# A change to a kernel

A Trainium2 kernel in Tile for eight cores. Each change is traced through the code before it is run; then its result is given, and at the end why.

## The inputs

From the reference program:

~~~python
kernel_name = 'mk_flamingo_gated_d1_seqx_r4_cf50c5'
~~~

The reference program's inputs, by name, type and shape, before any split over the cores:

~~~text
x: bfloat16 [8, 256, 512]
ctx_2048: bfloat16 [8, 256, 512]
g_xattn: bfloat16 [1]
g_ffn: bfloat16 [1]
L0_xattn_Wq: bfloat16 [512, 512]
L0_xattn_Wk: bfloat16 [128, 512]
L0_xattn_Wv: bfloat16 [128, 512]
L0_xattn_Wfc: bfloat16 [512, 512]
L0_xattn_bfc: bfloat16 [512]
L0_ffn_router_weight: bfloat16 [8, 512]
L0_ffn_sh_gate: bfloat16 [2048, 512]
L0_ffn_sh_up: bfloat16 [2048, 512]
L0_ffn_sh_down: bfloat16 [512, 2048]
L0_ffn_r_gate: bfloat16 [256, 512]
L0_ffn_r_up: bfloat16 [256, 512]
L0_ffn_r_down: bfloat16 [512, 256]
~~~

## The kernel

This version passes the check below.

~~~python
from concourse import mybir
from concourse.masks import make_identity
from concourse.replica_groups import get_cc_xor_peer_info
BF = mybir.dt.bfloat16
F32 = mybir.dt.float32
I32 = mybir.dt.int32
AF = mybir.ActivationFunctionType
OP = mybir.AluOpType
AX = mybir.AxisListType
ALL = ("core_a", "core_b", "hbm")
SHIFT, OFF = 0.28, (-64.0, 60.0)
PAD = 12
S_LO, S_HI = 1e-32, 1e34
def input_shard_spec():
    return {
        "x": (ALL, None, None),
        "ctx_2048": (ALL, None, None),
        "L0_xattn_Wfc": (ALL, None),
        "L0_ffn_sh_gate": (ALL, None),
        "L0_ffn_sh_up": (ALL, None),
        "L0_ffn_sh_down": (None, ALL),
        "L0_ffn_r_gate": (ALL, None),
        "L0_ffn_r_up": (ALL, None),
        "L0_ffn_r_down": (ALL, None),
    }
def kernel(tc, ins, outs):
    nc = tc.nc
    out = outs[0]
    from contextlib import ExitStack
    PE, ACT, DVE, POOL = mybir.EngineType.PE, mybir.EngineType.Activation, mybir.EngineType.DVE, mybir.EngineType.Pool
    with ExitStack() as ctx:
        cst = ctx.enter_context(tc.sbuf_pool(name="cst", bufs=1))
        wk = ctx.enter_context(tc.sbuf_pool(name="wk", bufs=2))
        ps = ctx.enter_context(tc.psum_pool(name="ps", bufs=1))
        def T(shape, dt, name):
            return cst.tile(shape, dt, name=name)
        def bank(tag, shape, dt=F32, bufs=1):
            return ps.tile(list(shape), dt, name=tag, tag=tag, bufs=bufs)
        SC = lambda shape=(128, 2, 512), dt=F32: bank("sc", shape, dt, bufs=2)
        GU = lambda shape=(128, 512), dt=F32: bank("gu", shape, dt, bufs=2)
        M = lambda shape=(128, 512), dt=F32: bank("m", shape, dt)
        DN = lambda shape=(128, 512), dt=F32: bank("dn", shape, dt)
        cs = lambda c: slice(c * 128, (c + 1) * 128)
        ctx.enter_context(tc.manual_schedule(engines={PE, ACT, DVE, POOL}))
        x_sb = T([128, 2, 512], BF, "x_sb")
        ctx_sb = T([128, 2, 512], BF, "ctx_sb")
        wk_sb = T([128, 512], BF, "wk_sb")
        wv_sb = T([128, 512], BF, "wv_sb")
        wq_sb = T([128, 4, 512], BF, "wq_sb")
        fc_sb = T([64, 512], BF, "fc_sb")
        g_sb = T([128, 2, 512], BF, "g_sb")
        u_sb = T([128, 2, 512], BF, "u_sb")
        d_sb = T([128, 4, 256], BF, "d_sb")
        rg_sb = T([32, 512], BF, "rg_sb")
        ru_sb = T([32, 512], BF, "ru_sb")
        rd_sb = T([64, 256], BF, "rd_sb")
        rt_sb = T([8, 512], BF, "rt_sb")
        bfc_sb = T([128, 512], BF, "bfc_sb")
        gx_sb = T([128, 2], BF, "gx_sb")
        xv = ins["x"][0].rearrange("(t p) d -> p t d", p=128)
        wqv = ins["L0_xattn_Wq"].rearrange("(b p) d -> p b d", p=128)
        gv = ins["L0_ffn_sh_gate"].rearrange("(b p) d -> p b d", p=128)
        uv = ins["L0_ffn_sh_up"].rearrange("(b p) d -> p b d", p=128)
        sp, aq = nc.sync.dma_start, nc.scalar.dma_start
        sp(out=x_sb[:, 0], in_=xv[:, 0])
        aq(out=wq_sb[:, 0:2], in_=wqv[:, 0:2])
        sp(out=wk_sb[:], in_=ins["L0_xattn_Wk"][:, :])
        aq(out=ctx_sb[:], in_=ins["ctx_2048"][0].rearrange("(t p) d -> p t d", p=128))
        sp(out=x_sb[:, 1], in_=xv[:, 1])
        sp(out=fc_sb[:], in_=ins["L0_xattn_Wfc"][:, :])
        sp(out=rg_sb[:], in_=ins["L0_ffn_r_gate"][:, :])
        sp(out=ru_sb[:], in_=ins["L0_ffn_r_up"][:, :])
        sp(out=g_sb[:, 0], in_=gv[:, 0])
        sp(out=u_sb[:, 0], in_=uv[:, 0])
        sp(out=wq_sb[:, 2:4], in_=wqv[:, 2:4])
        sp(out=wv_sb[:], in_=ins["L0_xattn_Wv"][:, :])
        sp(out=gx_sb[:, 0:1], in_=ins["g_xattn"][:].partition_broadcast(128))
        sp(out=gx_sb[:, 1:2], in_=ins["g_ffn"][:].partition_broadcast(128))
        sp(out=g_sb[:, 1], in_=gv[:, 1])
        sp(out=u_sb[:, 1], in_=uv[:, 1])
        sp(out=d_sb[:], in_=ins["L0_ffn_sh_down"].rearrange("(b p) d -> p b d", p=128))
        sp(out=rd_sb[:], in_=ins["L0_ffn_r_down"][:, :])
        sp(out=rt_sb[:], in_=ins["L0_ffn_router_weight"][:, :])
        sp(out=bfc_sb[:], in_=ins["L0_xattn_bfc"][:].partition_broadcast(128))
        wz = T([128, 512], BF, "wz")
        nc.vector.memset(wz[:].bitcast(F32), 0.0)
        mhalf = T([128, 1], F32, "mhalf")
        nc.vector.memset(mhalf[:], -0.5)
        warm = T([128, 1], F32, "warm")
        nc.scalar.activation(warm[:], mhalf[:], AF.Exp)
        ones = T([128, 128], BF, "ones")
        nc.gpsimd.memset(ones[:], 1.0)
        ident = T([128, 128], BF, "ident")
        make_identity(nc, ident[:])
        va = T([128, 2, 8, 17], BF, "va")
        nc.gpsimd.memset(va[:], 1.0)
        par = T([128, 2], F32, "par")
        for r in range(2):
            nc.vector.tensor_reduce(par[:, r:r + 1], ident[:].rearrange("p (j e) -> p j e", e=32)[:, :, 16 * r:16 * r + 16], axis=AX.XY, op=OP.add)
        qm, km = T([128, 1], BF, "qm"), T([128, 1], BF, "km")
        for m_, o in zip((qm, km), OFF):
            nc.vector.memset(m_[64:65, :], o)
        wqT = T([128, 4, 4, 128], BF, "wqT")
        wkT = T([128, 4, 128], BF, "wkT")
        wvT = T([128, 4, 128], BF, "wvT")
        V, A, G = nc.vector.tensor_copy, nc.scalar.copy, nc.gpsimd.tensor_copy
        def ln_stats(src, tagp):
            st = wk.tile([128, 6], F32, name=tagp + "st")
            nc.vector.bn_stats(st[:], src)
            return ln_rest(st, tagp)
        def ln_rest(st, tagp):
            mv = wk.tile([128, 2], F32, name=tagp + "mv")
            nc.vector.bn_aggr(mv[:], st[:])
            ve = wk.tile([128, 1], F32, name=tagp + "ve")
            nc.vector.tensor_scalar(ve[:], mv[:, 1:2], 1e-5, None, op0=OP.add)
            rs = wk.tile([128, 1], F32, name=tagp + "rs")
            nc.gpsimd.tensor_tensor(rs[:], ve[:], mhalf[:], op=OP.pow)
            return mv, rs
        def ln_apply(dst, src, mv, rs):
            nc.vector.tensor_scalar(dst, src, mv[:, 0:1], rs[:], op0=OP.subtract, op1=OP.mult)
        ctxT = T([128, 4, 256], BF, "ctxT")
        xn = T([128, 2, 512], BF, "xn")
        xnT = T([128, 2, 4, 128], BF, "xnT")
        kT = T([128, 2, 256], BF, "kT")
        qT = T([128, 2, 512], BF, "qT")
        def wq_T(b, pt):
            for c in range(4):
                nc.tensor.transpose(pt[:, c, :], wq_sb[:, b, cs(c)], ident[:])
        def wq_cp(b, pt, cp):
            cp(wqT[:, :, :, 32 * b:32 * b + 32].rearrange("p c h (g d) -> p c g h d", d=16),
               pt[:].rearrange("p c (g h d) -> p c g h d", g=2, d=16))
        def T4(pt, src, cols=4):
            for c in range(cols):
                nc.tensor.transpose(pt[:, c, :], src[:, cs(c)], ident[:])
        LO, HI, FULL = slice(0, 64), slice(64, 128), slice(0, 128)
        def q_mm(t, rr, pq, hhs=range(4)):
            for hh in hhs:
                for c in range(4):
                    nc.tensor.matmul(pq[rr, cs(hh % (pq.shape[1] // 128))], wqT[:, c, hh, rr], xnT[:, t, c, :], start=(c == 0), stop=(c == 3))
        def q_cp(t, rr, pq, cp, c=slice(0, 512)):
            cp(qT[rr, t, c], pq[rr, c] if pq.shape[1] == 512 else pq[rr, :])
        def k_mm(pk, kt):
            for c in range(4):
                nc.tensor.matmul(pk[:, cs(kt)], wkT[:, c, :], ctxT[:, c, cs(kt)], start=(c == 0), stop=(c == 3))
        def k_cp(pk, r, kt):
            nc.vector.tensor_scalar(kT[:, r, cs(kt)], pk[:, cs(kt)], par[:, r:r + 1], None, op0=OP.mult)
        def heat(tile_, n):
            for _ in range(n):
                nc.tensor.matmul(tile_, ones[:], wz[:, 0:tile_.shape[-1]], start=True, stop=True)
        P = [T([128, 2, 2, 2, 4, 128], BF, f"P{s}") for s in range(2)]
        at = [T([128, 512], BF, f"at{t}") for t in range(2)]
        aT = [T([128, 4, 128], BF, f"aT{t}") for t in range(2)]
        den = T([128, 4, 16], F32, "den")
        def p2_tile(t, s, k, mT=None):
            kt, r2 = k // 2, k % 2
            sc = SC()
            for i in range(2):
                r = slice(64 * s + 32 * i, 64 * s + 32 * i + 32)
                nc.tensor.matmul(sc[:, i, :], kT[r, r2, cs(kt)], qT[r, t, :], start=True, stop=(mT is None))
                if mT is not None:
                    nc.tensor.matmul(sc[:, i, :], mT[0][r, r2, :], mT[1][r], start=False, stop=True)
            nc.scalar.activation(P[s][:, kt, r2].rearrange("p i h q -> p (i h q)"), sc[:].rearrange("p i n -> p (i n)"), AF.Exp,
                                 scale=0.25, bias=cb[:] if mT is None else 0.0)
        def quad(t, k):
            kt, r2 = k // 2, k % 2
            sc = [SC(), SC()]
            for s in range(2):
                for i in range(2):
                    r = slice(64 * s + 32 * i, 64 * s + 32 * i + 32)
                    nc.tensor.matmul(sc[s][:, i, :], kT[r, r2, cs(kt)], qT[r, t, :], start=True, stop=True)
            for s in range(2):
                nc.scalar.activation(P[s][:, kt, r2].rearrange("p i h q -> p (i h q)"), sc[s][:].rearrange("p i n -> p (i n)"), AF.Exp, scale=0.25, bias=cb[:])
        def av(t, s, pool=None):
            po = (pool or M)([128, 16, 17])
            for kt, r2 in ((0, 0), (0, 1), (1, 0), (1, 1)):
                for i in range(2):
                    for hh in range(4):
                        j = 2 * i + r2
                        nc.tensor.matmul(po[:, 4 * j + hh, :], P[s][:, kt, r2, i, hh, :], va[:, kt, 4 * s + j, :],
                                         start=(kt == 0 and j == 0 and hh == 0), stop=(kt == 1 and j == 3 and hh == 3))
            rc = den[:, 2 * t + s, :].rearrange("p (h o) -> p h o", o=1)
            nc.vector.reciprocal(rc, po[:, :, 16:17])
            nc.vector.tensor_tensor(at[t][:, s * 256:(s + 1) * 256].rearrange("p (h d) -> p h d", d=16),
                                    po[:, :, 0:16], rc.broadcast_to([128, 16, 16]), op=OP.mult)
        def at_T(t, s, pool, cp):
            pa = pool([128, 2, 128], BF)
            T4(pa, at[t][:, s * 256:(s + 1) * 256], 2)
            cp(aT[t][:, 2 * s:2 * s + 2, :], pa[:])
        pA = T([128, 512], BF, "pA")
        pB = T([128, 1024], BF, "pB")
        pC = T([128, 1024], BF, "pC")
        pD = T([128, 1152], BF, "pD")
        aA = T([128, 8, 512], BF, "aA")
        aB = T([128, 8, 1024], BF, "aB")
        aC = T([128, 8, 1024], BF, "aC")
        aD = T([128, 8, 1152], BF, "aD")
        rtT = T([128, 4, 8], BF, "rtT")
        def tr(groups, cps, pool=None):
            pt = (pool or GU)([128, sum(n * len(srcs) for _, srcs, n in groups)], BF)
            o = 0
            for _, srcs, n in groups:
                for sap in srcs:
                    nc.tensor.transpose(pt[:, o:o + n], sap, ident[0:n, 0:n])
                    o += n
            o = 0
            for (dst, srcs, n), cp in zip(groups, cps):
                if cp is not None:
                    cp(dst, pt[:, o:o + n * len(srcs)])
                o += n * len(srcs)
        def send(a, p):
            with tc.collective(replica_groups=[list(range(8))], shared_outs=[a[:]], sems=1) as cc:
                inc = cc.remote_dma_broadcast_einops(a[:], p[:], remote_sem=cc.sems[0], repeat="R p f -> S p R f")
                cc.wait_inc(cc.sems[0], inc, acquire=[a[:]])
        bufs = [(aA, pA), (aB, pB), (aC, pC), (aD, pD)]
        wide = ExitStack()
        cc = wide.enter_context(tc.collective(replica_groups=[list(range(8))], shared_outs=[a[:] for a, _ in bufs], sems=len(bufs)))
        def put(i):
            a, p = bufs[i]
            inc = cc.remote_dma_broadcast_einops(a[:], p[:], remote_sem=cc.sems[i], repeat="R p f -> S p R f")
            assert inc == 16
        def take(i):
            cc.wait_inc(cc.sems[i], 16, acquire=[bufs[i][0][:]])
        C4 = lambda t_: [t_[:, cs(c)] for c in range(4)]
        cv = lambda a, o, c, n: a[:, :, o:o + c * n].rearrange("p r (c n) -> p r c n", c=c)
        fcw = cv(aA, 0, 4, 64)
        rgw, ruw = cv(aA, 256, 4, 32), cv(aA, 384, 4, 32)
        gw = [cv(aB, 0, 4, 128), cv(aC, 0, 4, 128)]
        uw = [cv(aB, 512, 4, 128), cv(aC, 512, 4, 128)]
        dw = aD[:, :, 0:1024]
        rdw = cv(aD, 1024, 2, 64)
        rgp = T([128, 2, 4, 128], BF, "rgp")
        rup = T([128, 2, 4, 128], BF, "rup")
        x1 = T([128, 2, 512], F32, "x1")
        xn2T = T([128, 2, 4, 128], BF, "xn2T")
        tg = T([128, 2], F32, "tg")
        tgh = T([128, 1], F32, "tgh")
        bt = T([128, 512], F32, "bt")
        xb = T([128, 2, 512], F32, "xb")
        def fc_mm(t, s, pf):
            for h in range(2):
                for c in (2 * s, 2 * s + 1):
                    nc.tensor.matmul(pf[h][:], aT[t][:, c, :], fcw[:, 4 * h:4 * h + 4, c, :], start=(c == 0), stop=(c == 3))
        def chain1(t, pf):
            st = wk.tile([128, 2, 6], F32, name="l2st")
            hc = [slice(256 * h, 256 * h + 256) for h in range(2)]
            for h in range(2):
                nc.vector.scalar_tensor_tensor(x1[:, t, hc[h]], pf[h][:].rearrange("p r n -> p (r n)"), tg[:, 0:1], xb[:, t, hc[h]], op0=OP.mult, op1=OP.add)
            for h in range(2):
                nc.vector.bn_stats(st[:, h, :], x1[:, t, hc[h]])
            return ln_rest(st, "l2")
        def chain2(t, ln, mid=None):
            mv, rs = ln
            xc = wk.tile([128, 512], BF, name="xc")
            nc.vector.tensor_scalar(xc[:], x1[:, t, :], mv[:, 0:1], None, op0=OP.subtract)
            if mid is not None:
                mid()
            xn2 = wk.tile([128, 512], BF, name="xn2")
            nc.vector.tensor_scalar(xn2[:], xc[:], rs[:], None, op0=OP.mult)
            return xn2
        def chain3(t, xn2, pool, cp=V):
            pa = pool([128, 4, 128], BF)
            T4(pa, xn2)
            cp(xn2T[:, t], pa[:])
        ys = [T([128, 8, 512], BF, f"ys{t}") for t in range(2)]
        CUTS = [(0, 256), (256, 384), (384, 512)]
        yh = [T([128, 8, 256], BF, f"yh{i}") for i in range(2)]
        hs = [[T([128, 2, 128], BF, f"h{t}{k}") for k in range(9)] for t in range(2)]
        cw = [T([128, 1], F32, f"cw{t}") for t in range(2)]
        rhs = lambda t, c: xn2T[:, t, c, :]
        def router(t):
            pl = M([128, 8])
            for c in range(4):
                nc.tensor.matmul(pl[:], rhs(t, c), rtT[:, c, :], start=(c == 0), stop=(c == 3))
            top = wk.tile([128, 8], F32, name="top")
            nc.vector.max(top[:], pl[:])
            nt = wk.tile([128, 1], F32, name="nt")
            nc.vector.tensor_scalar(nt[:], top[:, 0:1], -1.0, None, op0=OP.mult)
            e2 = wk.tile([128, 2], F32, name="e2")
            sm = wk.tile([128, 1], F32, name="sm")
            nc.scalar.activation(e2[:], top[:, 0:2], AF.Exp, bias=nt[:], accum_out=sm[:])
            def rest():
                rs = wk.tile([128, 1], F32, name="rsm")
                nc.vector.reciprocal(rs[:], sm[:])
                w2 = wk.tile([128, 2], F32, name="w2")
                nc.vector.tensor_scalar(w2[:], e2[:], rs[:], None, op0=OP.mult)
                nc.vector.tensor_reduce(cw[t][:], w2[:], axis=AX.X, op=OP.add)
                nc.vector.tensor_tensor(cw[t][:], cw[t][:], tgh[:], op=OP.mult)
            return rest
        def gu(t, k, pg, mid=None, early=False):
            if k == 0:
                ws = [lambda c, w=w, q=q: w[:, q, c, :] for w in (rgp, rup) for q in range(2)]
            else:
                b, rp = (k - 1) // 4, (k - 1) % 4
                ws = [lambda c, w=w[b], r=2 * rp + i: w[:, r, c, :] for w in (gw, uw) for i in range(2)]
            th = wk.tile([128, 2, 128], F32, name="th", bufs=3)
            for n, w in enumerate(ws):
                if n == 2:
                    if early:
                        nc.scalar.activation(th[:], pg[:, 0:2, :], AF.Tanh, scale=0.5)
                    if mid is not None:
                        mid()
                for c in range(4):
                    nc.tensor.matmul(pg[:, n, :], w(c), rhs(t, c), start=(c == 0), stop=(c == 3))
            if not early:
                nc.scalar.activation(th[:], pg[:, 0:2, :], AF.Tanh, scale=0.5)
            return th, pg
        def gu2(t, k, st):
            th, pg = st
            a = wk.tile([128, 2, 128], F32, name="sa", bufs=3)
            nc.vector.scalar_tensor_tensor(a[:], th[:], 1.0, pg[:, 0:2, :], op0=OP.add, op1=OP.mult)
            nc.vector.tensor_tensor(hs[t][k][:], a[:], pg[:, 2:4, :], op=OP.mult)
        x1r = [T([128, 512], F32, f"x1r{t}") for t in range(2)]
        def dn_r(t, pd):
            for q in range(2):
                nc.tensor.matmul(pd[:], hs[t][0][:, q, :], rdw[:, :, q, :], start=(q == 0), stop=(q == 1))
        def dn_e(t, pd):
            nc.vector.scalar_tensor_tensor(x1r[t][:], pd[:].rearrange("p r n -> p (r n)"), cw[t][:], x1[:, t, :], op0=OP.mult, op1=OP.add)
        def dn_s(t, k, pd):
            b, rp = (k - 1) // 4, (k - 1) % 4
            for i in range(2):
                nc.tensor.matmul(pd[:], hs[t][k][:, i, :], dw[:, 2 * rp + i, b * 512:(b + 1) * 512],
                                 start=(k == 1 and i == 0), stop=(k == 8 and i == 1))
        def dn_h(k, cut, pd):
            b, rp = (k - 1) // 4, (k - 1) % 4
            for i in range(2):
                nc.tensor.matmul(pd[:], hs[1][k][:, i, :], dw[:, 2 * rp + i, b * 512 + cut[0]:b * 512 + cut[1]],
                                 start=(k == 1 and i == 0), stop=(k == 8 and i == 1))
        def y_h(i, pd):
            b, e = CUTS[i]
            y = T([128, e - b], BF, f"yo{i}")
            nc.vector.scalar_tensor_tensor(y[:], pd[:], tgh[:], x1r[1][:, b:e], op0=OP.mult, op1=OP.add)
            return y
        def end_h(ysrc):
            n = len(CUTS)
            with tc.collective(replica_groups=[list(range(8))], shared_outs=[y[:] for y in yh], sems=n) as cc:
                for arm in tc.SwitchCoreId([POOL], n=128):
                    rank = arm.logical % 8
                    peer = get_cc_xor_peer_info(arm.logical, rank, node_id_4=arm.node_id_4)
                    for i, (b, e) in enumerate(CUTS):
                        o = b % 256
                        cc.remote_dma(yh[b // 256][:, rank, o:o + e - b], ysrc[i][:], remote_sem=cc.sems[i], pid=peer.peer_pid,
                                      routing_id=peer.peer_routing_id, dma_engine_mask=peer.peer_dma_mask)
                    if rank == 0:
                        inc = sum(bin(get_cc_xor_peer_info(arm.logical + r, r, node_id_4=arm.node_id_4).peer_dma_mask).count("1")
                                  for r in range(8))
                        for i, (b, e) in enumerate(CUTS):
                            cc.wait_inc(cc.sems[i], inc, acquire=[yh[b // 256][:]])
            for i in range(2):
                nc.sync.dma_start(out=out[:, 128:256, i * 256:(i + 1) * 256].rearrange("r p d -> p r d"), in_=yh[i][:])
        def end(t, pd):
            y = T([128, 512], BF, f"y{t}")
            nc.vector.scalar_tensor_tensor(y[:], pd[:], tgh[:], x1r[t][:], op0=OP.mult, op1=OP.add)
            send(ys[t], y)
            nc.sync.dma_start(out=out[:, t * 128:(t + 1) * 128, :].rearrange("r p d -> p r d"), in_=ys[t][:])
        G4 = (128, 4, 128)
        B4 = ([128, 4, 128], BF)
        hot = DN()
        heat(hot[:], 7)
        ln0 = ln_stats(x_sb[:, 0, :], "l1")
        q0, q1 = GU(*B4), GU(*B4)
        wq_T(0, q0)
        wq_T(1, q1)
        wq_cp(1, q1, A)
        ln_apply(xn[:, 0, :], x_sb[:, 0, :], *ln0)
        wq_cp(0, q0, V)
        px = M(*B4)
        T4(px, xn[:, 0, :])
        V(xnT[:, 0], px[:])
        pc = SC(*B4)
        T4(pc, ctx_sb[:, 0])
        A(ctxT[:, :, cs(0)], pc[:])
        pw = DN(*B4)
        T4(pw, wk_sb)
        V(wkT[:], pw[:])
        pc = SC(*B4)
        T4(pc, ctx_sb[:, 1])
        pqa, pqb = GU((128, 256)), M((128, 256))
        q_mm(0, LO, pqa, (0, 1))
        nc.vector.tensor_reduce(qm[LO, :], pqa[LO, :], axis=AX.X, op=OP.max, apply_absolute_value=True)
        q_cp(0, LO, pqa, A, slice(0, 256))
        pk = DN((128, 256))
        k_mm(pk, 0)
        nc.vector.tensor_reduce(km[LO, :], pk[LO, 0:128], axis=AX.X, op=OP.max, apply_absolute_value=True)
        k_cp(pk, 0, 0)
        q_mm(0, LO, pqb, (2, 3))
        q_cp(0, LO, pqb, A, slice(256, 512))
        A(ctxT[:, :, cs(1)], pc[:])
        pcb = SC((128, 1))
        nc.tensor.matmul(pcb[:], qm[0:65, :].broadcast_to([65, 128]), km[0:65, :], start=True, stop=True)
        cb = T([128, 1], F32, "cb")
        nc.vector.tensor_scalar(cb[:], pcb[:], -SHIFT / 16, 0.0, op0=OP.mult, op1=OP.min)
        k_cp(pk, 1, 0)
        q2, q3 = GU(*B4), GU(*B4)
        wq_T(2, q2)
        nc.scalar.activation(tg[:], gx_sb[:], AF.Tanh)
        p2_tile(0, 0, 0)
        wq_T(3, q3)
        wq_cp(2, q2, V)
        k_mm(pk, 1)
        p2_tile(0, 0, 1)
        wq_cp(3, q3, V)
        k_cp(pk, 0, 1)
        k_cp(pk, 1, 1)
        st1 = wk.tile([128, 6], F32, name="l1st")
        nc.vector.bn_stats(st1[:], x_sb[:, 1, :])
        pq = GU()
        q_mm(0, HI, pq, (0, 1))
        p2_tile(0, 0, 2)
        ln1 = ln_rest(st1, "l1")
        q_mm(0, HI, pq, (2, 3))
        q_cp(0, HI, pq, V)
        p2_tile(0, 0, 3)
        ln_apply(xn[:, 1, :], x_sb[:, 1, :], *ln1)
        ptA = M((128, 512), BF)
        tr([(pA[:, 0:256], C4(fc_sb), 64), (pA[:, 256:512], C4(rg_sb) + C4(ru_sb), 32)], [None, None], lambda *a: ptA)
        V(pA[:], ptA[:])
        put(0)
        nc.gpsimd.tensor_scalar(tgh[:], tg[:, 1:2], 0.5, None, op0=OP.mult)
        nc.gpsimd.tensor_scalar(bt[:], bfc_sb[:], tg[:, 0:1], None, op0=OP.mult)
        nc.gpsimd.tensor_tensor(xb[:, 0, :], x_sb[:, 0, :], bt[:], op=OP.add)
        p2_tile(0, 1, 0)
        pt = GU(*B4)
        T4(pt, wv_sb)
        V(wvT[:], pt[:])
        px = DN(*B4)
        T4(px, xn[:, 1, :])
        V(xnT[:, 1], px[:])
        p2_tile(0, 1, 1)
        pv = GU([128, 2, 128])
        for kt in range(2):
            for c in range(4):
                nc.tensor.matmul(pv[:, kt, :], ctxT[:, c, cs(kt)], wvT[:, c, :], start=(c == 0), stop=(c == 3))
        V(va[:, :, :, 0:16], pv[:].rearrange("p k (g d) -> p k g d", d=16))
        p2_tile(0, 1, 2)
        ptb = M([128, 1024], BF)
        tr([(pB[:], C4(g_sb[:, 0]) + C4(u_sb[:, 0]), 128)], [V], lambda *a: ptb)
        take(0)
        put(1)
        p2_tile(0, 1, 3)
        av(0, 0, DN)
        av(0, 1, GU)
        for q in range(2):
            nc.gpsimd.tensor_copy(rgp[:, q].rearrange("p c (r n) -> p r c n", r=4), rgw[:, 4 * q:4 * q + 4])
            nc.gpsimd.tensor_copy(rup[:, q].rearrange("p c (r n) -> p r c n", r=4), ruw[:, 4 * q:4 * q + 4])
        at_T(0, 0, M, A)
        pq = GU()
        q_mm(1, FULL, pq, (0, 1))
        q_cp(1, FULL, pq, A, slice(0, 256))
        pf0 = DN((128, 4, 64)), M((128, 4, 64))
        at_T(0, 1, GU, V)
        fc_mm(0, 0, pf0)
        fc_mm(0, 1, pf0)
        q_mm(1, FULL, pq, (2, 3))
        q_cp(1, FULL, pq, A, slice(256, 512))
        ln = chain1(0, pf0)
        ptc = GU([128, 1024], BF)
        tr([(pC[:], C4(g_sb[:, 1]) + C4(u_sb[:, 1]), 128)], [None], lambda *a: ptc)
        quad(1, 0)
        ptd = GU([128, 1024], BF)
        tr([(pD[:, 0:1024], [d_sb[:, o, cs(b)] for b in range(2) for o in range(4)], 128)], [None], lambda *a: ptd)
        pte = M([128, 160], BF)
        tr([(pD[:, 1024:1152], [rd_sb[:, cs(c)] for c in range(2)], 64), (rtT[:].rearrange("p c n -> p (c n)"), C4(rt_sb), 8)], [None, None], lambda *a: pte)
        xn2 = chain2(0, ln)
        V(pC[:], ptc[:])
        put(2)
        chain3(0, xn2, DN)
        quad(1, 1)
        V(pD[:, 0:1024], ptd[:])
        V(pD[:, 1024:1152], pte[:, 0:128])
        V(rtT[:].rearrange("p c n -> p (c n)"), pte[:, 128:160])
        put(3)
        nc.gpsimd.tensor_tensor(xb[:, 1, :], x_sb[:, 1, :], bt[:], op=OP.add)
        for y in yh:
            nc.gpsimd.memset(y[:].bitcast(F32), 0.0)
        take(1)
        take(2)
        s0 = gu(0, 0, GU(G4))
        rest0 = router(0)
        s1 = gu(0, 1, GU(G4), lambda: quad(1, 2))
        gu2(0, 0, s0)
        rest0()
        s0 = gu(0, 2, M(G4))
        gu2(0, 1, s1)
        s1 = gu(0, 3, DN(G4), lambda: quad(1, 3))
        gu2(0, 2, s0)
        s0 = gu(0, 4, GU(G4))
        gu2(0, 3, s1)
        s1 = gu(0, 5, GU(G4), lambda: (av(1, 0), av(1, 1, SC)), True)
        gu2(0, 4, s0)
        at_T(1, 0, M, A)
        s0 = gu(0, 6, SC(G4), lambda: at_T(1, 1, SC, A))
        gu2(0, 5, s1)
        mm = T([128, 2], F32, "mm")
        nc.vector.tensor_reduce(mm[:, 0:1], den[:], axis=AX.XY, op=OP.max)
        nc.vector.tensor_reduce(mm[:, 1:2], den[:], axis=AX.XY, op=OP.min)
        pf1 = M((128, 4, 64)), DN((128, 4, 64))
        fc_mm(1, 0, pf1)
        fc_mm(1, 1, pf1)
        s1 = gu(0, 7, SC(G4))
        ln = chain1(1, pf1)
        b0 = T([128, 1], F32, "b0")
        bad = T([128, 1], BF, "bad")
        flag = T([1, 1], I32, "flag")
        def verdict():
            nc.vector.tensor_scalar(b0[:], mm[:, 0:1], 1.0 / S_LO, None, op0=OP.is_gt)
            nc.vector.scalar_tensor_tensor(bad[:], mm[:, 1:2], 1.0 / S_HI, b0[:], op0=OP.is_lt, op1=OP.add)
        xn2 = chain2(1, ln, verdict)
        take(3)
        wide.close()
        s2 = gu(0, 8, GU(G4))
        pd0 = DN()
        dn_s(0, 1, pd0)
        pb = GU([1, 1])
        nc.tensor.matmul(pb[:], bad[:], ones[:, 0:1], start=True, stop=True)
        V(flag[:], pb[:])
        chain3(1, xn2, M, A)
        pr = GU((128, 8, 64))
        dn_r(0, pr)
        gu2(0, 6, s0)
        gu2(0, 7, s1)
        gu2(0, 8, s2)
        dn_e(0, pr)
        s0 = gu(1, 1, SC(G4))
        gu2(1, 1, s0)
        fv = nc.values_load(flag[0:1, 0:1], min_val=0, max_val=256)
        s0 = gu(1, 2, SC(G4))
        gu2(1, 2, s0)
        for k in range(2, 9):
            dn_s(0, k, pd0)
        with tc.If(fv > 0):
            Mp = T([128, 4, 128], BF, "Mp")
            nc.vector.memset(Mp[:].bitcast(F32), 0.0)
            mTs = T([128, 4, 128], BF, "mTs")
            on = T([128, 2, 128], BF, "on")
            for r2 in range(2):
                sel = wk.tile([128, 1], F32, name="sel")
                nc.vector.tensor_reduce(sel[:], ident[:].rearrange("p (j e) -> p j e", e=32)[:, :, 2 * r2:2 * r2 + 2], axis=AX.XY, op=OP.add)
                nc.vector.tensor_scalar(on[:, r2, :], ones[:], sel[:], None, op0=OP.mult)
            for t in range(2):
                for s in range(2):
                    for i in range(2):
                        for r2 in range(2):
                            r = slice(64 * s + 32 * i, 64 * s + 32 * i + 32)
                            o = 64 * s + 32 * i + 2 * r2
                            sc = SC((128, 4, 256))
                            for hh in range(4):
                                nc.tensor.matmul(sc[:, hh, :], qT[r, t, cs(hh)], kT[r, r2, :], start=True, stop=True)
                            mx = wk.tile([128, 4], F32, name="mx")
                            nc.vector.tensor_reduce(mx[:], sc[:], axis=AX.X, op=OP.max, negate=True)
                            V(Mp[:, :, o], mx[:])
                            nc.vector.tensor_tensor(Mp[:, :, o + 1], mx[:], Mp[:, :, o], op=OP.subtract)
                    pm = M([128, 4, 128], BF)
                    for hh in range(4):
                        nc.tensor.transpose(pm[:, hh, :], Mp[:, hh, :], ident[:])
                    V(mTs[:], pm[:])
                    for k in range(4):
                        p2_tile(t, s, k, (on, mTs))
                    av(t, s)
                    at_T(t, s, GU, V)
                pf = GU((128, 4, 64)), GU((128, 4, 64))
                fc_mm(t, 0, pf)
                fc_mm(t, 1, pf)
                chain3(t, chain2(t, chain1(t, pf)), M)
            router(0)()
            for k in range(9):
                gu2(0, k, gu(0, k, GU(G4)))
            pr = GU((128, 8, 64))
            dn_r(0, pr)
            dn_e(0, pr)
            for k in range(1, 9):
                dn_s(0, k, pd0)
            for k in (1, 2):
                gu2(1, k, gu(1, k, GU(G4)))
            heat(GU()[:], PAD)
        rest1 = router(1)
        s0 = gu(1, 3, SC(G4))
        end(0, pd0)
        rest1()
        s1 = gu(1, 0, GU(G4))
        gu2(1, 3, s0)
        s0 = gu(1, 4, SC(G4))
        gu2(1, 0, s1)
        s1 = gu(1, 5, GU(G4))
        gu2(1, 4, s0)
        s0 = gu(1, 6, SC(G4))
        gu2(1, 5, s1)
        s1 = gu(1, 7, GU(G4))
        gu2(1, 6, s0)
        pr = M((128, 8, 64))
        dn_r(1, pr)
        dn_e(1, pr)
        s0 = gu(1, 8, SC(G4))
        gu2(1, 7, s1)
        ysrc = []
        for i, (cut, pool) in enumerate(zip(CUTS, (DN, M, GU, GU))):
            pd = pool((128, cut[1] - cut[0]))
            for k in range(1, 9):
                if i == 0 and k == 8:
                    gu2(1, 8, s0)
                dn_h(k, cut, pd)
            ysrc.append(y_h(i, pd))
        end_h(ysrc)
~~~

## The check

Each version is built for the chip and then run in the instruction-level simulator with its race detector on. The run must end, and the outputs must be finite and agree with the reference within bounds. A version can fail by a data race, a semaphore race, a deadlock, NaN or inf, wrong values, a read of memory that it has not written, or a refusal by the build. The simulator fills memory that was never written with NaN and refuses most reads of bytes that still belong to an earlier tile. Tile gives a tile its slot at its first write; tiles of one tag take their slots in the order in which the code first writes them, while other ready work may be reordered; a deadlock over slots is found when the kernel is built.

## Change 1, to the kernel above

~~~diff
--- before.py
+++ after.py
@@ -104,22 +104,31 @@
         wkT = T([128, 4, 128], BF, "wkT")
         wvT = T([128, 4, 128], BF, "wvT")
         V, A, G = nc.vector.tensor_copy, nc.scalar.copy, nc.gpsimd.tensor_copy
-        def ln_stats(src, tagp):
-            st = wk.tile([128, 6], F32, name=tagp + "st")
-            nc.vector.bn_stats(st[:], src)
-            return ln_rest(st, tagp)
-        def ln_rest(st, tagp):
-            mv = wk.tile([128, 2], F32, name=tagp + "mv")
+        sts = {}
+        def ln_tile(name, n):
+            st = T([128, 6 * n + 3], F32, name)
+            nc.gpsimd.memset(st[:, 6 * n:6 * n + 2], 0.0)
+            nc.gpsimd.memset(st[:, 6 * n + 2:6 * n + 3], 512 * 1e-5)
+            sts[name] = st
+        ln_tile("a0", 1)
+        ln_tile("a1", 1)
+        ln_tile("b0", 2)
+        ln_tile("b1", 2)
+        def ln_rest(st):
+            mv = wk.tile([128, 2], F32, name="mv")
             nc.vector.bn_aggr(mv[:], st[:])
-            ve = wk.tile([128, 1], F32, name=tagp + "ve")
-            nc.vector.tensor_scalar(ve[:], mv[:, 1:2], 1e-5, None, op0=OP.add)
-            rs = wk.tile([128, 1], F32, name=tagp + "rs")
-            nc.gpsimd.tensor_tensor(rs[:], ve[:], mhalf[:], op=OP.pow)
+            rs = wk.tile([128, 1], F32, name="rs")
+            nc.gpsimd.tensor_tensor(rs[:], mv[:, 1:2], mhalf[:], op=OP.pow)
             return mv, rs
-        def ln_apply(dst, src, mv, rs):
-            nc.vector.tensor_scalar(dst, src, mv[:, 0:1], rs[:], op0=OP.subtract, op1=OP.mult)
+        def ln_apply(src, mv, rs, mid=None):
+            xc = wk.tile([128, 512], BF, name="xc")
+            nc.vector.tensor_scalar(xc[:], src, mv[:, 0:1], None, op0=OP.subtract)
+            if mid is not None:
+                mid()
+            xn = wk.tile([128, 512], BF, name="xn")
+            nc.vector.tensor_scalar(xn[:], xc[:], rs[:], None, op0=OP.mult)
+            return xn
         ctxT = T([128, 4, 256], BF, "ctxT")
-        xn = T([128, 2, 512], BF, "xn")
         xnT = T([128, 2, 4, 128], BF, "xnT")
         kT = T([128, 2, 256], BF, "kT")
         qT = T([128, 2, 512], BF, "qT")
@@ -241,22 +250,15 @@
                 for c in (2 * s, 2 * s + 1):
                     nc.tensor.matmul(pf[h][:], aT[t][:, c, :], fcw[:, 4 * h:4 * h + 4, c, :], start=(c == 0), stop=(c == 3))
         def chain1(t, pf):
-            st = wk.tile([128, 2, 6], F32, name="l2st")
+            st = sts[f"b{t}"]
             hc = [slice(256 * h, 256 * h + 256) for h in range(2)]
             for h in range(2):
                 nc.vector.scalar_tensor_tensor(x1[:, t, hc[h]], pf[h][:].rearrange("p r n -> p (r n)"), tg[:, 0:1], xb[:, t, hc[h]], op0=OP.mult, op1=OP.add)
             for h in range(2):
-                nc.vector.bn_stats(st[:, h, :], x1[:, t, hc[h]])
-            return ln_rest(st, "l2")
+                nc.vector.bn_stats(st[:, 6 * h:6 * h + 6], x1[:, t, hc[h]])
+            return ln_rest(st)
         def chain2(t, ln, mid=None):
-            mv, rs = ln
-            xc = wk.tile([128, 512], BF, name="xc")
-            nc.vector.tensor_scalar(xc[:], x1[:, t, :], mv[:, 0:1], None, op0=OP.subtract)
-            if mid is not None:
-                mid()
-            xn2 = wk.tile([128, 512], BF, name="xn2")
-            nc.vector.tensor_scalar(xn2[:], xc[:], rs[:], None, op0=OP.mult)
-            return xn2
+            return ln_apply(x1[:, t, :], *ln, mid)
         def chain3(t, xn2, pool, cp=V):
             pa = pool([128, 4, 128], BF)
             T4(pa, xn2)
@@ -356,15 +358,16 @@
         B4 = ([128, 4, 128], BF)
         hot = DN()
         heat(hot[:], 7)
-        ln0 = ln_stats(x_sb[:, 0, :], "l1")
+        nc.vector.bn_stats(sts["a0"][:, 0:6], x_sb[:, 0, :])
+        ln0 = ln_rest(sts["a0"])
         q0, q1 = GU(*B4), GU(*B4)
         wq_T(0, q0)
         wq_T(1, q1)
         wq_cp(1, q1, A)
-        ln_apply(xn[:, 0, :], x_sb[:, 0, :], *ln0)
+        xn = ln_apply(x_sb[:, 0, :], *ln0)
         wq_cp(0, q0, V)
         px = M(*B4)
-        T4(px, xn[:, 0, :])
+        T4(px, xn)
         V(xnT[:, 0], px[:])
         pc = SC(*B4)
         T4(pc, ctx_sb[:, 0])
@@ -401,16 +404,15 @@
         wq_cp(3, q3, V)
         k_cp(pk, 0, 1)
         k_cp(pk, 1, 1)
-        st1 = wk.tile([128, 6], F32, name="l1st")
-        nc.vector.bn_stats(st1[:], x_sb[:, 1, :])
+        nc.vector.bn_stats(sts["a1"][:, 0:6], x_sb[:, 1, :])
         pq = GU()
         q_mm(0, HI, pq, (0, 1))
         p2_tile(0, 0, 2)
-        ln1 = ln_rest(st1, "l1")
+        ln1 = ln_rest(sts["a1"])
         q_mm(0, HI, pq, (2, 3))
         q_cp(0, HI, pq, V)
         p2_tile(0, 0, 3)
-        ln_apply(xn[:, 1, :], x_sb[:, 1, :], *ln1)
+        xn = ln_apply(x_sb[:, 1, :], *ln1)
         ptA = M((128, 512), BF)
         tr([(pA[:, 0:256], C4(fc_sb), 64), (pA[:, 256:512], C4(rg_sb) + C4(ru_sb), 32)], [None, None], lambda *a: ptA)
         V(pA[:], ptA[:])
@@ -423,7 +425,7 @@
         T4(pt, wv_sb)
         V(wvT[:], pt[:])
         px = DN(*B4)
-        T4(px, xn[:, 1, :])
+        T4(px, xn)
         V(xnT[:, 1], px[:])
         p2_tile(0, 1, 1)
         pv = GU([128, 2, 128])
~~~

### Trace

1. The hunks in order.
 - Hunk 1 drops `ln_stats` and the old `ln_apply`. It adds `sts` and `ln_tile(name, n)`, with four calls: "a0" and "a1" (n=1, 9 floats) and "b0" and "b1" (n=2, 15 floats). All four are made by `T`, so they lie in pool `cst` with bufs=1, and each is filled by two GpSimd memsets. `ln_rest` loses its `ve` step and its prefix: wk names "l1mv"/"l2mv" become "mv", and "l1rs"/"l2rs" become "rs". The new `ln_apply` allocates "xc" and "xn" in wk. The fixed `xn` tile of [128, 2, 512] goes.
 - Hunk 2: `chain1` takes `sts[f"b{t}"]` and writes columns 0:6 and 6:12. `chain2` calls `ln_apply`.
 - Hunk 3: x tile 0 uses `sts["a0"]`, and `xn` is now the returned tile.
 - Hunk 4: x tile 1 uses `sts["a1"]`.
 - Hunk 5: `T4(px, xn)` reads the second returned tile.
 No PSUM bank or semaphore is touched.

2. Is the arithmetic still a layer norm? `bn_stats` leaves six values for 512 elements, which are two triples. The added triple is (0, 0, 512·1e-5). Read as (count, mean, count times variance), it adds nothing to the count or mean and adds 0.00512 to the summed squares, and 0.00512 / 512 = 1e-5. For "b", two `bn_stats` of 256 elements fill columns 0..11 and the extra triple sits at 12..14; the total count is again 512. So `mv[:, 1:2]` already holds variance plus 1e-5, and the pow by -0.5 gives the same `rs`. The Trainium skill does not say the layout of the triple; the choice of constants fits only that layout, and the old 12-value input for `chain1` shows that more than one pair aggregates. A zero count is only a weight.

3. Are all columns written before `bn_aggr(mv[:], st[:])`? For "a0", columns 0:6 come from `bn_stats`, 6:8 from the first memset and 8:9 from the second. For "b0", 0:6 and 6:12 come from the h loop, and 12:14 and 14:15 from the memsets. No gap is left. The GpSimd memsets feed a Vector read, and Tile orders that pair. SBUF is a legal target for GpSimd.

4. Does the pow still have legal operands? `nc.gpsimd.tensor_tensor(rs[:], mv[:, 1:2], mhalf[:], op=OP.pow)` reads two [128, 1] fp32 SBUF operands. `mhalf` is memset earlier. The operands are legal.

5. Do the wk rotations (bufs=2) hold? "mv" and "rs": number 1 is ln0 and number 2 is ln1; number 3 is `chain1(0)`, which needs number 1 released after the first `ln_apply`, long past. "xc" and "xn": number 1 is read by `T4(px, xn)` into M before anything else. Number 2 is written at the second `ln_apply` and read by `T4(px, xn)` into DN. Number 3, in `chain2(0, ln)`, comes after that. Number 4, in `chain2(1, ln, verdict)`, needs number 2 gone, which it is. Python scope is also sound: the local `xn` in `ln_apply` does not disturb the outer one, and the call `*ln, mid` lands on (mv, rs, mid).

6. Does any new `cst` name meet an old one? `T` passes only `name=`, with no tag. It contains a single `return cst.tile(...)`, so the tag must come from the name; otherwise all the constants would compete for one slot in a bufs=1 pool. The names "a0", "a1" and "b1" appear nowhere else: the neighbours are "at0", "aT0", "aA" and "bt". But near the end stands `b0 = T([128, 1], F32, "b0")`, used by `verdict`. That makes two tiles of tag "b0" in a pool with one buffer: the statistics tile [128, 15] and the verdict tile [128, 1].

7. When does the first "b0" tile let go of the slot? It takes the slot at its GpSimd memset near the start. Its release depends on all its accessors. The first trip is `chain1(0, pf0)`: two `bn_stats` and one `bn_aggr`. `chain1(1, pf1)` uses "b1". Then inside `with tc.If(fv > 0):` the loop `for t in range(2)` runs `chain3(t, chain2(t, chain1(t, pf)), M)`. At t=0 this takes `sts["b0"]` again, with writes to 0:6 and 6:12 and a `bn_aggr` read. So the last accessor is in the If block, whether or not the branch is taken at run time.

8. Where is the second "b0" first written? It is written in `verdict`, by `nc.vector.tensor_scalar(b0[:], mm[:, 0:1], 1.0 / S_LO, ...)`, called as `mid` from `chain2(1, ln, verdict)`. That precedes the If block in code order, and DVE is in `manual_schedule`, so its instructions keep that order.

9. Can the write get its slot? It waits for the release of the statistics tile, which follows the t=0 `bn_aggr` in the If block. That `bn_aggr` stands on DVE after the verdict write. The block's condition also depends on it: `fv` is loaded from `flag`, `flag` is copied from `pb`, `pb` is the matmul over `bad`, and `bad` is computed from `b0`. So the verdict `b0` needs the release, the release needs the If block, and the If block needs the verdict. Both data dependence and engine order close the cycle. No reordering breaks it, and bufs=1 offers no second slot.

10. Could sharing be harmless if the old tile were dead? It would be, if only the main path used `sts["b0"]`; the If body's reuse keeps it alive. Previously `chain1` took a fresh "l2st" tile from wk each call, so nothing lived across the verdict.

11. Weighing: the statistics algebra, coverage and wk rotation close. The name "b0" gives a slot cycle that is certain on every schedule and is met while the kernel is built, before any value is computed. The forecast is a deadlock over the `cst` slot "b0".

Verdict before the run: it deadlocks (chance of passing: 5 in 100).

### Result

The version deadlocked.

~~~text
concourse.bass_interp.DeadlockException: Deadlock detected!
Tile b0_934 (needed by I-939, InstTensorScalarPtr from kernel.py::507) is waiting for a slot of tag 'b0' (without tag= or offset=, a tile's tag is its name) of pool 'cst' (bufs=1); all of that tag's slots are held by b0_171.
If the tiles on a line above must be live at the same time, raise bufs= for their tag or give some of them another tag.
Core 0, ins I-940, InstTensorScalarPtr from kernel.py::508 deadlocked waiting for instruction I-939, InstTensorScalarPtr from kernel.py::507 to complete in instruction I-940
Core 0, ins I-942, InstTensorScalarPtr from kernel.py::129 deadlocked waiting for instruction I-940, InstTensorScalarPtr from kernel.py::508 to start in instruction I-942
Core 0, ins I-967, InstMatmult from kernel.py::516 deadlocked waiting for instruction I-940, InstTensorScalarPtr from kernel.py::508 to complete in instruction I-967
Core 0, ins I-968, InstTensorCopy from kernel.py::517 deadlocked waiting for instruction I-967, InstMatmult from kernel.py::516 to complete in instruction I-968
Core 0, ins I-968, InstTensorCopy from kernel.py::517 deadlocked waiting for instruction I-942, InstTensorScalarPtr from kernel.py::129 to start in instruction I-968
Core 0, ins I-970, InstMatmult from kernel.py::143 deadlocked waiting for instruction I-942, InstTensorScalarPtr from kernel.py::129 to complete in instruction I-970
Core 0, ins I-970, InstMatmult from kernel.py::143 deadlocked waiting for instruction I-967, InstMatmult from kernel.py::516 to start in instruction I-970
Core 0, ins I-971, InstMatmult from kernel.py::143 deadlocked waiting for instruction I-942, InstTensorScalarPtr from kernel.py::129 to complete in instruction I-971
Core 0, ins I-971, InstMatmult from kernel.py::143 deadlocked waiting for instruction I-970, InstMatmult from kernel.py::143 to start in instruction I-971
Core 0, ins I-972, InstMatmult from kernel.py::143 deadlocked waiting 
~~~

## Trying a fix

Steps 6 to 9 found this fault. Tile b0_934 is the [128, 1] tile of `verdict`, first written by I-939; b0_171, holding the one slot of tag 'b0' in pool 'cst', is the [128, 15] tile of `ln_tile("b0", 2)`. The statistics tiles need names that no other `T` call uses.

~~~diff
--- before.py
+++ after.py
@@ -107,5 +107,5 @@
         sts = {}
         def ln_tile(name, n):
-            st = T([128, 6 * n + 3], F32, name)
+            st = T([128, 6 * n + 3], F32, "st_" + name)
             nc.gpsimd.memset(st[:, 6 * n:6 * n + 2], 0.0)
             nc.gpsimd.memset(st[:, 6 * n + 2:6 * n + 3], 512 * 1e-5)
~~~

The statistics tiles become "st_a0", "st_a1", "st_b0" and "st_b1", names found nowhere else, while the keys of `sts` stay. The verdict's "b0" then has its slot to itself and the cycle is gone. Four small tiles add 192 bytes per partition in all. The remaining risk is what the deadlock hid: whether `bn_aggr` takes three or five triples, one with a count of zero, and yields the variance plus 1e-5. The old code gave it only whole pairs. Chance of passing: 85 in 100.

The patched version passed the check.

The run confirms that the new tile names free the "b0" slot and that nothing hidden behind the deadlock fails the check; the patched version was not run on a chip. The patch cures the fault and gives up no part of the change. The pass shows outputs within bounds, not the exact 1e-5. "Four small tiles add 192 bytes" counts the data of the change's statistics tiles before padding: the patch itself only parts one shared slot into two.

## Why change 1 failed

The rule that decides the case is the one the message states: without `tag=` or `offset=`, a tile's tag is its name. `T` passes only `name=`, so equal names in the one-buffer pool `cst` mean one slot. The message names the holder, b0_171, but not what keeps it alive; that its last accessor is the t=0 `bn_aggr` in the If block is read from the code. Before the change `verdict` alone had a tile named "b0", and `chain1` took a fresh "l2st" tile from `wk` at each call, so no statistics tile outlived the verdict.

On a chip. The build stops while the instructions are being ordered, so no program exists and nothing reaches a chip.

The trace in hindsight. The forecast was right, by the right cause. Step 6 found the two tiles of one name; steps 7 to 9 decided the case, and they hold.

Step 2 overstates one point: the constants do not fit "only that layout", because the first two are both 0.0 and would fit as well with count and mean exchanged. Step 1 says that each statistics tile is filled by two memsets; they write only its last three columns, as step 3 counts.

The message settles step 6's inference that the tag comes from the name. Step 2 rested on a guess about the layout of the `bn_stats` triple; the patched version keeps those lines and passed, so the simulator accepts the extra triple with outputs within bounds. That does not settle the chip. Step 8 stands on the printed `manual_schedule` line.

To carry over. When a change adds named tiles to a one-buffer pool whose tags default to names, search the whole kernel for each new name, and find the last accessor of the earlier tile, conditional blocks included, before judging a shared name harmless.
